# A change to a kernel

A Trainium2 kernel in raw Bass. Each change is traced through the code before it is run; then its result is given, and at the end why.

## The inputs

From the reference program:

~~~python
kernel_name = 'mk_macaron_d1_jaxref_r8_9c7f76'
~~~

The reference program's inputs, by name, type and shape:

~~~text
L0_attn_hidden_states: float32 [16, 256, 128]
L0_attn_attention_mask: int32 [4, 512]
L0_attn_Wk: float32 [128, 128]
L0_attn_bk: float32 [128]
L0_attn_Wka: float32 [128, 128]
L0_attn_bka: float32 [128]
L0_attn_Wv: float32 [128, 128]
L0_attn_bv: float32 [128]
L0_attn_gamma: float32 [128]
L0_attn_beta: float32 [128]
L0_ffn_w1_w: float32 [512, 128]
L0_ffn_w1_s: float32 [512]
L0_ffn_w2_w: float32 [512, 128]
L0_ffn_w2_s: float32 [512]
L0_ffn_h1_w: float32 [512, 512]
L0_ffn_h1_s: float32 [512]
L0_ffn_h2_w: float32 [512, 512]
L0_ffn_h2_s: float32 [512]
L0_ffn_w3_w: float32 [128, 512]
L0_ffn_w3_s: float32 [128]
~~~

## The kernel

This version passes the check below. Parts that the changes do not touch are left out, as marked.

~~~python
from contextlib import ExitStack
import concourse.bass as bass
from concourse import mybir
P = 128
F32 = mybir.dt.float32
F32R = mybir.dt.float32r
I32 = mybir.dt.int32
U16 = mybir.dt.uint16
ALU = mybir.AluOpType
ACT = mybir.ActivationFunctionType
AX_X = mybir.AxisListType.X
TOK = 512
SUB = TOK // P
ACT_Z = 2
EPS = 1e-5
WARM_UP = 10
VEC = {"s1": (0, 4), "s2": (4, 4), "sh1": (8, 4), "sh2": (12, 4), "s3": (16, 1),
       "gamma": (17, 1), "beta": (18, 1), "bk": (19, 1), "bka": (20, 1), "bv": (21, 1)}
NVEC = 22
START = {
    "PE": (
        "",
        "t p1.0 p1.1 p1.2 p1.3 flag:sum",
    ),
    "ACT": (
        "zwait z",
        "t bits:h1.3 tanh.0 bits:h2.0 tanh.1 high1.0 bits:h2.1 tanh.2 high1.1 bits:h2.3 tanh.3 high1.2 high1.3",
    ),
    "DVE": (
        "stats aggr veps bits:w1 norm",
        "bits:w2 vec:scales t bits:h1.0 bits:h1.1 bits:h1.2 gate.0 up.0 gate.1 up.1 bits:h2.2 gate.2 up.2 bits:w3 "
        "flag:raise flag:copy gate.3 up.3 low1.3 stats aggr veps",
    ),
}
FIRST_STEP = {
    "PE": "p2a.0 p2a.1 p2b.0 p2b.1 p2.2 p2.3 t p1.0 p1.1 p3.0 p1.2 p3.1 p1.3 p3.2 p3.3",
    "ACT": "gelu2.0 high2.0 gelu2.1 high2.1 1:zwait 1:z gelu2.2 high2.2 t gelu2.3 tanh.0 high2.3 tanh.1 high1.0 "
           "gelu3.0 high1.1 tanh.2 high3.0 gelu3.1 tanh.3 high1.2 high3.1 zwait z gelu3.2 high1.3 high3.2 gelu3.3 "
           "high3.3",
    "DVE": "low2.0 1:norm low2.1 low2.2 t stats low2.3 aggr veps gate.0 up.0 gate.1 up.1 low1.0 low1.1 gate.2 up.2 "
           "low3.0 gate.3 up.3 low1.2 norm low3.1 low1.3 low3.2 low3.3",
}
ORDER = {
    "PE": (
        "p2.0 p2.1 t p2.2 p1.0 p1.1 p2.3 a:t p1.2 p4 p1.3 a:keys p3.0 p3.1 dt a:logits p3.2 p3.3",
        "t p2.0 p2.1 p1.0 p1.1 p4 p2.2 a:values p2.3 b:t dt p1.2 p1.3 a:dt p3.0 b:keys p3.1 p3.2 p3.3 "
        "b:logits",
# ... lines 48 to 50 left out
    "ACT": (
        "gelu2.0 t high2.0 gelu2.1 high2.1 a:zwait gelu2.2 tanh.0 a:z high2.2 tanh.1 gelu2.3 a:t tanh.2 "
        "high1.0 zwait high2.3 high1.1 z tanh.3 high1.2 p4 a:keys gelu3.0 high1.3 high3.0 gelu3.1 a:logits "
        "high3.1 gelu3.2 gelu3.3 high3.2 high3.3",
        "t b:zwait gelu2.0 gelu2.1 b:z high2.0 tanh.0 high2.1 gelu2.2 p4 tanh.1 high2.2 gelu2.3 high1.0 b:t "
        "high1.1 high2.3 tanh.2 tanh.3 b:keys gelu3.0 high1.2 gelu3.1 high3.0 high3.1 high1.3 gelu3.2 "
        "high3.2 zwait gelu3.3 high3.3 b:logits z",
        "gelu2.0 p4 high2.0 gelu2.1 t high2.1 tanh.0 gelu2.2 high2.2 tanh.1 gelu2.3 high1.0 high2.3 high1.1 "
        "tanh.2 gelu3.0 high3.0 tanh.3 gelu3.1 high3.1 high1.2 gelu3.2 high3.2 high1.3 gelu3.3 zwait "
        "high3.3 z",
        "gelu2.0 t gelu2.1 high2.0 high2.1 tanh.0 gelu2.2 high2.2 gelu2.3 high2.3 tanh.1 tanh.2 high1.0 "
# ... lines 62 to 78 left out
POOL_FIRST = 3
AHEAD = {"stats": 2, "aggr": 2, "veps": 2, "norm": 2, "zwait": 2, "z": 2, "t": 1, "p1": 1, "tanh": 1, "gate": 1,
         "up": 1, "high1": 1, "low1": 1, "p4": -1, "dt": -1}
def macaron_block(nc, x, w1t, w2t, h1t, h2t, w3t, wkt, wkat, wvt, vecs, out, seq):
    D = wkt.shape[0]
    ntok = x.shape[1] // D * P
    HID = w1t.shape[1]
    MC = HID // P
    NT = ntok // TOK
    NB = ntok // P
    SCALE = float(D) ** -0.5
    assert D == P and TOK % seq == 0
    with ExitStack() as ctx:
        def sb(name, shape, dt=F32):
            return ctx.enter_context(nc.sbuf_tensor(name, shape, dt))
        def bank(name):
            return ctx.enter_context(nc.psum_tensor(name, [P, TOK], F32))
        def sem(name):
            return ctx.enter_context(nc.semaphore(name))
# ... lines 98 to 100 left out
        raw = {n: sb(f"raw_{n}", [P, k * m]) for n, (k, m) in names.items()}
        whi = {n: sb(f"hi_{n}", [P, k * m], F32R) for n, (k, m) in names.items()}
        wk = sb("wk", [P, D])
        wka = sb("wka", [P, D])
        wv = sb("wv", [P, D])
        ident = sb("ident", [P, P])
        seen = {(n, k): sb(f"seen_{n}_{k}", [P, HID]) for n, k in (("h1", 3), ("h2", 0), ("h2", 1), ("h2", 3))}
        z = sb("z", [P, TOK])
        xn_first = sb("xn_first", [P, TOK])
        xn_hi = sb("xn_hi", [P, TOK], F32R)
        xn_lo = sb("xn_lo", [P, TOK], F32R)
        tanh_b = [sb(f"tanh_{i}", [P, TOK]) for i in range(2)]
        gate_b = [sb(f"gate_{i}", [P, TOK]) for i in range(2)]
        full1 = [sb(f"full1_{i}", [P, TOK]) for i in range(2)]
        full23 = [sb(f"full23_{i}", [P, TOK]) for i in range(2)]
        act_hi = {n: sb(f"act{n}_hi", [P, MC, TOK], F32R) for n in (1, 2, 3)}
        act_lo = {n: sb(f"act{n}_lo", [P, MC, TOK], F32R) for n in (1, 2, 3)}
        delta = sb("delta", [P, TOK])
        adelta = sb("adelta", [P, TOK])
        h_t = sb("h_t", [P, TOK])
        keys = sb("keys", [P, TOK])
        kw = sb("kw", [P, TOK])
        csum = sb("csum", [P, TOK])
        rcsum = sb("rcsum", [P, TOK])
# ... lines 125 to 127 left out
        ones = sb("ones", [P, seq])
        vec = sb("vec", [P, NVEC])
        half = sb("half", [P, SUB])
        s1_half = sb("s1_half", [P, MC])
        s12_half = sb("s12_half", [P, MC])
        s3_half = sb("s3_half", [P, 1])
        bka_s = sb("bka_s", [P, 1])
        parts = [(n, k) for n in ("w1", "w2", "h1", "h2", "w3") for k in range(MC if n[0] == "h" else 1)]
        bits = sb("bits", [P, len(parts)])
        inexact = sb("inexact", [P, 1])
        flag_i = sb("flag_i", [P, 1], I32)
        stats = sb("stats", [P, SUB, 6])
        mv = sb("mv", [P, SUB, 2])
        veps = sb("veps", [P, SUB])
        fence = sb("fence", [P, 1])
        primed = sb("primed", [P, 1])
        neg_mean = sb("neg_mean", [P, SUB])
        rstd = sb("rstd", [P, SUB])
        nmr = sb("nmr", [P, SUB])
        gate_ps = [bank(f"gate_ps{i}") for i in range(2)]
        up_ps = [bank(f"up_ps{i}") for i in range(2)]
        hid_ps = [bank(f"hid_ps{i}") for i in range(2)]
        y_ps = bank("y_ps")
        xt_ps = bank("xt_ps")
        s_x0, s_x1t, s_xr, s_vec, s_w1, s_w2, s_w3, s_watt, s_out = (
            sem(n) for n in ("s_x0", "s_x1t", "s_xr", "s_vec", "s_w1", "s_w2", "s_w3", "s_watt", "s_out"))
        s_x0_half = sem("s_x0_half")
        s_h1 = [sem(f"s_h1_{k}") for k in range(MC)]
        s_h2 = [sem(f"s_h2_{k}") for k in range(MC)]
        s_const = sem("s_const")
        s_small = sem("s_small")
        s_whi = {n: sem(f"s_whi_{n}") for n in names}
        s_bits = sem("s_bits")
        s_inexact = sem("s_inexact")
        s_bn, s_mv, s_ve, s_pow, s_z, s_t = (sem(n) for n in ("s_bn", "s_mv", "s_ve", "s_pow", "s_z", "s_t"))
        s_nmr, s_za, s_t_half = sem("s_nmr"), sem("s_za"), sem("s_t_half")
        s_xhi, s_xlo = sem("s_xhi"), sem("s_xlo")
        s_fps = sem("s_fps")
        s_flag = sem("s_flag")
        s_gp, s_p1, s_tanh, s_gate, s_full1 = (sem(n) for n in ("s_gp", "s_p1", "s_tanh", "s_gate", "s_full1"))
        s_p = {n: sem(f"s_p{n}") for n in (2, 3)}
        s_gelu = {n: sem(f"s_gelu{n}") for n in (2, 3)}
        s_hi = {n: sem(f"s_hi{n}") for n in (1, 2, 3)}
        s_lo = {n: sem(f"s_lo{n}") for n in (1, 2, 3)}
        s_p4, s_delta, s_dt, s_x1 = (sem(n) for n in ("s_p4", "s_delta", "s_dt", "s_x1"))
        s_ht, s_key, s_keysb, s_att, s_kw, s_val = (
            sem(n) for n in ("s_ht", "s_key", "s_keysb", "s_att", "s_kw", "s_val"))
        s_cs, s_rc, s_wg, s_wgk, s_pool, s_adelta, s_at, s_x2 = (
            sem(n) for n in ("s_cs", "s_rc", "s_wg", "s_wgk", "s_pool", "s_adelta", "s_at", "s_x2"))
        def act_z(t):
            return 1 if isinstance(t, int) and t == 0 else ACT_Z
        def loaded(n, k):
            return {"w1": s_w1, "w2": s_w2, "w3": s_w3, "h1": s_h1[k], "h2": s_h2[k]}[n]
        def part(of, n, k):
            return of[n][:, k * HID:(k + 1) * HID]
        def col(name, m=0):
            return vec[:, VEC[name][0] + m:VEC[name][0] + m + 1]
        def wblk(parts, name, k, m):
            n = names[name][1]
            return parts[name][:, k * n + m * P:k * n + (m + 1) * P]
        def xblk(t, j):
            return x_sb[:, bass.ds(t * TOK + j * P, P)]
        def gate_home(T, m):
            return y_ps if isinstance(T, int) and (T, m) == (0, 2) else gate_ps[m % 2]
        def up_home(T, m):
            return hid_ps[1] if isinstance(T, int) and (T, m) == (0, 2) else up_ps[m % 2]
        def low_halves(n, k):
            return part(raw, n, k).bitcast(U16).rearrange("p (c two) -> p c two", two=2)[:, :, 0]
        block = ctx.enter_context(nc.Block())
        @block.sync
        def _(eng):
            def xload(t0, t1, s):
                eng.dma_start(x_sb[:, t0 * TOK:t1 * TOK], x[:, t0 * TOK:t1 * TOK]).then_inc(s, 16)
            eng.dma_start(x_sb[:, 0:TOK // 2], x[:, 0:TOK // 2]).then_inc(s_x0, 16)
            eng.dma_start(raw["w1"][:, :], w1t).then_inc(s_w1, 16)
            for k in (0, 2):
                eng.dma_start(part(raw, "h1", k), h1t[:, k * HID:(k + 1) * HID]).then_inc(s_h1[k], 16)
            xload(1, 2, s_x1t)
            for k in range(MC):
                eng.dma_start(part(raw, "h2", k), h2t[:, k * HID:(k + 1) * HID]).then_inc(s_h2[k], 16)
            eng.dma_start(raw["w3"][:, :], w3t).then_inc(s_w3, 16)
            eng.wait_ge(s_h2[MC - 1], 16)
            eng.wait_ge(s_w3, 16)
            xload(2, NT, s_xr)
            for dst, src in ((wk, wkt), (wka, wkat), (wv, wvt)):
                eng.dma_start(dst[:, :], src).then_inc(s_watt, 16)
            with eng.Fori(0, NT) as t:
                eng.wait_ge(s_x1, t + (NT + 1))
                eng.dma_start(out[:, bass.ds(t * TOK, TOK)],
                              x_sb[:, bass.ds(t * TOK + NT * TOK, TOK)]).then_inc(s_out, 16)
            eng.wait_ge(s_out, 16 * NT)
        @block.gpsimd
        def _(eng):
            for s in (s_adelta, s_x2, s_wgk, s_za):
                eng.sem_inc(s, 1)
            eng.memset(ident[:, :], 0.0).then_inc(s_const, 1)
            eng.memset(ones[:, :], 1.0).then_inc(s_const, 1)
            eng.memset(half[:, :], -0.5).then_inc(s_const, 1)
            eng.wait_ge(s_const, 3)
            eng.affine_select(out=ident[:, :], in_=ident[:, :], compare_op=ALU.not_equal, fill=1.0,
                              base=0, pattern=[[-1, P]], channel_multiplier=1).then_inc(s_const, 1)
            def norm(n):
                eng.wait_ge(s_ve, n + 1)
                eng.wait_ge(s_za, n + 1)
                eng.tensor_tensor(rstd[:, :], veps[:, :], half[:, :], ALU.pow).then_inc(s_pow, 1)
                eng.wait_ge(s_pow, n + 1)
                eng.tensor_tensor(nmr[:, :], neg_mean[:, :], rstd[:, :], ALU.mult).then_inc(s_nmr, 1)
            def hi(n, k):
                eng.wait_ge(loaded(n, k), 16)
                eng.tensor_copy(part(whi, n, k), part(raw, n, k)).then_inc(s_whi[n], 1)
            def low1(m):
                eng.wait_ge(s_hi[1], m + 1)
                eng.tensor_tensor(act_lo[1][:, m, :], full1[m % 2][:, :], act_hi[1][:, m, :].bitcast(F32),
                                  ALU.subtract).then_inc(s_lo[1], 1)
            norm(0)
            for k in range(MC):
                hi("h1", k)
            hi("w1", 0)
            hi("w2", 0)
            hi("h2", 0)
            for m in range(POOL_FIRST):
                low1(m)
                hi("h2", m + 1)
            norm(1)
            hi("w3", 0)
            with eng.Fori(2, 3 * NT) as n:
                norm(n)
        GROUP, ATT = 3, 2
        FIRST = 2
        LOOPS = NT // ATT
        assert FIRST + GROUP * LOOPS + 2 == 2 * NT
        def schedule(engine, emit, start):
            def step(i, order, L):
                for item in order.split():
                    which, _, stage = item.rpartition(":")
                    stage, _, chunk = stage.partition(".")
                    chunk = int(chunk) if chunk else None
                    if which in ("hi", "bits", "flag", "vec"):
                        emit(which, chunk, stage, L)
                    elif which.isdigit():
                        emit(stage, chunk, int(which), L)
                    elif which and L is not None:
                        emit("att_" + stage, chunk, ATT * L + "ab".index(which), L)
                    elif not which:
                        t = i + AHEAD.get(stage, 0)
                        if not isinstance(t, int) or 0 <= t < 2 * NT:
                            emit(stage, chunk, t, L)
            eng, orders = {"PE": nc.tensor, "ACT": nc.scalar, "DVE": nc.vector}[engine], ORDER[engine]
            if start:
                step(-2, START[engine][0], None)
                step(-1, START[engine][1], None)
                return
            step(0, FIRST_STEP[engine], None)
            for i in range(1, FIRST):
                step(i, orders[GROUP], None)
            with eng.Fori(0, LOOPS) as L:
                for s in range(GROUP):
                    step(GROUP * L + (FIRST + s), orders[s], L)
            for i in range(2 * NT - 2, 2 * NT + 1):
                step(i, orders[GROUP], None)
        class Uses:
            def __init__(self, start, per_loop):
                self.n, self.per_loop, self.loop_base = start, per_loop, None
            def peek(self, L):
                if L is not None and self.loop_base is None:
                    self.loop_base = self.n
                if L is None and self.loop_base is not None:
                    assert self.n == self.loop_base + self.per_loop
                    self.n, self.loop_base = self.n + (LOOPS - 1) * self.per_loop, None
                return self.n if L is None else L * self.per_loop + self.n
            def next(self, L):
                n = self.peek(L)
                self.n += 1
                return n
        @block.tensor
        def _(eng):
            def products(ps, blocks, done, general, first=True, last=True):
                seq_ = []
                for name, k, m, hi, lo in blocks:
                    for a, ready in (hi, lo):
                        if general:
                            seq_.append((wblk(raw, name, k, m), a.bitcast(F32), ready))
                        else:
                            seq_.append((wblk(whi, name, k, m), a, ready))
                for n, (w, a, ready) in enumerate(seq_):
                    if ready is not None:
                        eng.wait_ge(*ready)
                    mm = eng.matmul(ps, w, a, start=(first and n == 0), stop=(last and n == len(seq_) - 1))
                if done is not None:
                    mm.then_inc(done, 1)
            def layer(n, T, k, wait):
                c = MC * T + k + 1
                return ((act_hi[n][:, k, :], (s_hi[n], c) if wait else None),
                        (act_lo[n][:, k, :], (s_lo[n], c) if wait else None))
            def transpose4(dst, src, done, js=range(SUB)):
                for j in js:
                    mm = eng.transpose(dst[:, j * P:(j + 1) * P], src[:, j * P:(j + 1) * P], ident[:, :])
                mm.then_inc(done, 1)
            def p1(T, m, general):
                c = MC * T + m
                if isinstance(T, int) and T == 1 and m == 0:
                    eng.wait_ge(s_whi["w1"], 1)
                    eng.wait_ge(s_whi["w2"], 1)
                if isinstance(T, int) and (T, m) == (1, 0):
                    eng.wait_ge(s_full1, 1)
                else:
                    eng.wait_ge(s_full1, c - 1)
                hi, lo = (xn_hi[:, :], (s_xhi, T + 1)), (xn_lo[:, :], (s_xlo, T + 1))
                if m > 0:
                    hi, lo = (hi[0], None), (lo[0], None)
                products(gate_ps[m % 2][:, :], [("w1", 0, m, hi, lo)], s_gp, general)
                products(up_ps[m % 2][:, :], [("w2", 0, m, (hi[0], None), (lo[0], None))], s_p1, general)
            def p1_first(m):
                if m == 0:
                    eng.wait_ge(s_w1, 16)
                    eng.wait_ge(s_w2, 16)
                    eng.wait_ge(s_xhi, 1)
                    eng.wait_ge(s_xlo, 1)
                if m == 3:
                    eng.wait_ge(s_full1, 2)
                eng.matmul(gate_home(0, m)[:, :], wblk(raw, "w1", 0, m), xn_first[:, :], start=True,
                           stop=True).then_inc(s_gp, 1)
                eng.matmul(up_home(0, m)[:, :], wblk(raw, "w2", 0, m), xn_first[:, :], start=True,
                           stop=True).then_inc(s_p1, 1)
            def p23(n, T, m, general, ks=range(MC)):
                prev, w = (1, "h1") if n == 2 else (2, "h2")
                first, last = ks[0] == 0, ks[-1] == MC - 1
                if isinstance(T, int) and T == 0 and m == 0 and first:
                    eng.wait_ge(s_whi[w], MC)
                if isinstance(T, int) and (n, T, m) == (2, 0, 1) and first:
                    eng.wait_ge(s_full1, 3)
                if not first:
                    pass
                elif n == 2 and m < 2:
                    if not (isinstance(T, int) and T == 0):
                        eng.wait_ge(s_gelu[3], MC * T - MC + m + 3)
                elif n == 3 and m < 2:
                    eng.wait_ge(s_gelu[2], MC * T + m + 3)
                else:
                    eng.wait_ge(s_gelu[n], MC * T + m - 1)
                products(hid_ps[m % 2][:, :], [(w, k, m, *layer(prev, T, k, wait=(m == 0))) for k in ks],
                         s_p[n] if last else None, general, first, last)
            def flag_sum():
                eng.wait_ge(s_inexact, 1)
                eng.matmul(hid_ps[0][0:1, 0:1], inexact[:, 0:1], ones[:, 0:1], start=True, stop=True).then_inc(s_fps, 1)
            def stages(general, transposed, xt_reader):
                norms = Uses(transposed, GROUP + ATT)
                last = {"xt": xt_reader, "y": [(s_gate, 3)], "inside": False}
                def free(bank, reader):
                    for s, n in last[bank]:
                        eng.wait_ge(s, n)
                    last[bank] = [reader]
                def emit(stage, chunk, t, L):
                    if L is not None and not last["inside"]:
                        last.update(xt=[(s_xlo, GROUP * L + FIRST), (s_adelta, ATT * L + 1)],
                                    y=[(s_x1, GROUP * L + (FIRST - 1)), (s_x2, ATT * L + 1)], inside=True)
                    if L is None and last["inside"]:
                        last.update(xt=[(s_xlo, 2 * NT - 1), (s_adelta, NT + 1)],
                                    y=[(s_x1, 2 * NT - 3), (s_x2, NT + 1)], inside=False)
                    if stage == "flag":
                        flag_sum()
                    elif stage == "p1" and isinstance(t, int) and t == 0:
                        p1_first(chunk)
                    elif stage == "p1":
                        p1(t, chunk, general)
                    elif stage in ("p2a", "p2b"):
                        p23(2, t, chunk, general, range(0, 2) if stage == "p2a" else range(2, MC))
                    elif stage in ("p2", "p3"):
                        p23(int(stage[1]), t, chunk, general)
                    elif stage in ("t", "att_t"):
                        n = norms.next(L)
                        eng.wait_ge(s_z, n + 1)
                        eng.wait_ge(s_za, n + 2)
                        free("xt", (s_xlo if stage == "t" else s_ht, t + 1))
                        if isinstance(t, int) and t == 0:
                            transpose4(xt_ps, z, s_t, range(0, SUB // 2))
                            transpose4(y_ps, z, s_t_half, range(SUB // 2, SUB))
                        else:
                            transpose4(xt_ps, z, s_t)
                    elif stage == "p4":
                        if isinstance(t, int) and t == 0:
                            eng.wait_ge(s_whi["w3"], 1)
                        free("y", (s_delta, t + 1))
                        products(y_ps[:, :], [("w3", k, 0, *layer(3, t, k, wait=True)) for k in range(MC)],
                                 s_p4, general)
                    elif stage == "dt":
                        free("y", (s_x1, t + 1))
                        transpose4(y_ps, delta, s_dt)
                    elif stage == "att_keys":
                        free("xt", (s_keysb, t + 1))
                        eng.wait_ge(s_watt, 48)
                        eng.matmul(xt_ps[:, :], wk[:, :], h_t[:, :], start=True, stop=True).then_inc(s_key, 1)
                    elif stage == "att_logits":
                        free("xt", (s_kw, t + 1))
                        eng.matmul(xt_ps[:, :], wka[:, :], keys[:, :], start=True, stop=True).then_inc(s_att, 1)
                    elif stage == "att_values":
                        free("xt", (s_adelta, t + 2))
                        eng.matmul(xt_ps[:, :], wv[:, :], h_t[:, :], start=True, stop=True).then_inc(s_val, 1)
                    elif stage == "att_dt":
                        eng.wait_ge(s_adelta, t + 2)
                        free("y", (s_x2, t + 2))
                        transpose4(y_ps, adelta, s_at)
                return emit
            eng.wait_ge(s_const, 4)
            for _ in range(WARM_UP):
                eng.matmul(y_ps[0:1, 0:seq], ones[:, 0:1], ones[:, :], start=True, stop=True)
            schedule("PE", stages(False, 0, []), True)
            with eng.register("flag") as flag:
                eng.wait_ge(s_flag, 1)
                eng.reg_load(flag, flag_i[0:1, 0:1])
                with eng.If_eq(flag, 0):
                    schedule("PE", stages(False, 1, [(s_xhi, 1), (s_xlo, 1)]), False)
                with eng.Else():
                    schedule("PE", stages(True, 1, [(s_xhi, 1), (s_xlo, 1)]), False)
        @block.scalar
        def _(eng):
            eng.dma_start(x_sb[:, TOK // 2:TOK], x[:, TOK // 2:TOK]).then_inc(s_x0_half, 16)
            eng.dma_start(raw["w2"][:, :], w2t).then_inc(s_w2, 16)
            eng.dma_start(vec[:, :], vecs).then_inc(s_vec, 16)
            for k in (1, 3):
                eng.dma_start(part(raw, "h1", k), h1t[:, k * HID:(k + 1) * HID]).then_inc(s_h1[k], 16)
            eng.wait_ge(s_const, 3)
            eng.activation(primed[:, :], half[:, 0:1], ACT.Gelu)
            def hi(n, k):
                eng.wait_ge(loaded(n, k), 16)
                eng.activation(part(whi, n, k), part(raw, n, k), ACT.Copy).then_inc(s_whi[n], 1)
            def tanh(T, m):
                c = MC * T + m
                if isinstance(T, int) and c == 0:
                    eng.wait_ge(s_small, 4)
                eng.wait_ge(s_gp, c + 1)
                if not (isinstance(T, int) and c < 2):
                    eng.wait_ge(s_gate, c - 1)
                eng.activation(tanh_b[m % 2][:, :], gate_home(T, m)[:, :], ACT.Tanh,
                               scale=s1_half[:, m:m + 1]).then_inc(s_tanh, 1)
            def high1(T, m):
                eng.wait_ge(s_full1, MC * T + m + 1)
                eng.activation(act_hi[1][:, m, :], full1[m % 2][:, :], ACT.Copy).then_inc(s_hi[1], 1)
            def gelu(n, T, m):
                eng.wait_ge(s_p[n], MC * T + m + 1)
                if n == 2 and m < 2:
                    if not (isinstance(T, int) and T == 0):
                        eng.wait_ge(s_lo[3], MC * T - MC + m + 3)
                elif n == 3 and m < 2:
                    eng.wait_ge(s_lo[2], MC * T + m + 3)
                else:
                    eng.wait_ge(s_lo[n], MC * T + m - 1)
                eng.activation(full23[m % 2][:, :], hid_ps[m % 2][:, :], ACT.Gelu,
                               scale=col("sh1" if n == 2 else "sh2", m)).then_inc(s_gelu[n], 1)
            def high23(n, T, m):
                eng.wait_ge(s_gelu[n], MC * T + m + 1)
                eng.activation(act_hi[n][:, m, :], full23[m % 2][:, :], ACT.Copy).then_inc(s_hi[n], 1)
            def or_bits(n, k):
                eng.wait_ge(loaded(n, k), 16)
                q = parts.index((n, k))
                eng.activation(seen[n, k][:, :], low_halves(n, k), ACT.Copy, accum_out=bits[:, q:q + 1]).then_inc(s_bits, 1)
            def z_blocks(t):
                for j in range(act_z(t)):
                    zz = eng.activation(z[:, j * P:(j + 1) * P], xblk(t, j), ACT.Identity, bias=nmr[:, j:j + 1],
                                        scale=rstd[:, j:j + 1])
                zz.then_inc(s_za, 1)
            norms, z_norms = Uses(0, GROUP + ATT), Uses(0, GROUP + ATT)
            def emit(stage, chunk, t, L):
                if stage == "hi":
                    hi(t, chunk or 0)
                elif stage == "bits":
                    or_bits(t, chunk or 0)
                elif stage == "tanh":
                    tanh(t, chunk)
                elif stage == "high1":
                    high1(t, chunk)
                elif stage in ("zwait", "att_zwait"):
                    n = z_norms.next(L)
                    eng.wait_ge(s_nmr, n + 1)
                    if not isinstance(n, int) or n > 0:
                        eng.wait_ge(s_t, n)
                elif stage in ("z", "att_z"):
                    z_blocks(t)
                elif stage in ("gelu2", "gelu3"):
                    gelu(int(stage[-1]), t, chunk)
                elif stage in ("high2", "high3"):
                    high23(int(stage[-1]), t, chunk)
                elif stage == "p4":
                    eng.wait_ge(s_p4, t + 1)
                    eng.activation(delta[:, :], y_ps[:, :], ACT.Copy, scale=s3_half[:, 0:1]).then_inc(s_delta, 1)
                elif stage == "t":
                    eng.wait_ge(s_t, norms.next(L) + 1)
                    if isinstance(t, int) and t == 0:
                        eng.activation(xn_first[:, 0:TOK // 2], xt_ps[:, 0:TOK // 2], ACT.Copy).then_inc(s_xhi, 1)
                    else:
                        eng.activation(xn_hi[:, :], xt_ps[:, :], ACT.Copy).then_inc(s_xhi, 1)
                elif stage == "att_t":
                    eng.wait_ge(s_t, norms.next(L) + 1)
                    eng.activation(h_t[:, :], xt_ps[:, :], ACT.Identity, bias=col("beta"),
                                   scale=col("gamma")).then_inc(s_ht, 1)
                elif stage == "att_keys":
                    eng.wait_ge(s_key, t + 1)
                    eng.wait_ge(s_wgk, t + 1)
                    eng.activation(keys[:, :], xt_ps[:, :], ACT.Identity, bias=col("bk")).then_inc(s_keysb, 1)
                elif stage == "att_logits":
                    eng.wait_ge(s_att, t + 1)
                    eng.activation(kw[:, :], xt_ps[:, :], ACT.Exp, bias=bka_s[:, 0:1],
                                   scale=SCALE).then_inc(s_kw, 1)
            schedule("ACT", emit, True)
            schedule("ACT", emit, False)
        @block.vector
        def _(eng):
            def scales():
                eng.wait_ge(s_vec, 16)
                eng.tensor_scalar(s1_half[:, :], vec[:, 0:MC], 0.5, None, ALU.mult).then_inc(s_small, 1)
                eng.tensor_scalar(s3_half[:, :], col("s3"), 0.5, None, ALU.mult).then_inc(s_small, 1)
                eng.tensor_scalar(bka_s[:, :], col("bka"), SCALE, None, ALU.mult).then_inc(s_small, 1)
                eng.wait_ge(s_small, 3)
                eng.tensor_tensor(s12_half[:, :], s1_half[:, :], vec[:, 4:4 + MC], ALU.mult).then_inc(s_small, 1)
            def or_bits(n, k):
                eng.wait_ge(loaded(n, k), 16)
                q = parts.index((n, k))
                eng.tensor_reduce(bits[:, q:q + 1], low_halves(n, k), AX_X, ALU.max).then_inc(s_bits, 1)
            def raise_flag():
                eng.wait_ge(s_bits, len(parts))
                eng.tensor_reduce(inexact[:, :], bits[:, :], AX_X, ALU.max).then_inc(s_inexact, 1)
            def copy_flag():
                eng.wait_ge(s_fps, 1)
                eng.tensor_copy(flag_i[0:1, :], hid_ps[0][0:1, 0:1]).then_inc(s_flag, 1)
            def norm_stats(t):
                for j in range(SUB):
                    if isinstance(t, int) and (t, j) == (0, SUB // 2):
                        eng.wait_ge(s_x0_half, 16)
                    eng.bn_stats(stats[:, j, :], xblk(t, j)).then_inc(s_bn, 1)
            def norm_aggr(n):
                eng.wait_ge(s_bn, SUB * n + SUB)
                eng.memset(fence[:, :], 0.0)
                for j in range(SUB):
                    eng.bn_aggr(mv[:, j, :], stats[:, j, :]).then_inc(s_mv, 1)
            def norm_veps(n, a, b):
                eng.wait_ge(s_mv, SUB * n + SUB)
                eng.tensor_scalar(neg_mean[:, :], mv[:, :, 0], -1.0, None, ALU.mult)
                eng.tensor_scalar(veps[:, :], mv[:, :, 1], a, b, ALU.mult, ALU.add).then_inc(s_ve, 1)
            def norm_apply(n, t):
                if isinstance(n, int) and n == 0:
                    eng.wait_ge(s_pow, 1)
                else:
                    eng.wait_ge(s_nmr, n + 1)
                    eng.wait_ge(s_t, n)
                for j in range(act_z(t), SUB):
                    zz = eng.tensor_scalar(z[:, j * P:(j + 1) * P], xblk(t, j), mv[:, j, 0:1], rstd[:, j:j + 1],
                                           ALU.subtract, ALU.mult)
                zz.then_inc(s_z, 1)
            def gate(T, m):
                c = MC * T + m
                eng.wait_ge(s_tanh, c + 1)
                if not (isinstance(T, int) and c < 2):
                    eng.wait_ge(s_full1, c - 1)
                eng.scalar_tensor_tensor(gate_b[m % 2][:, :], tanh_b[m % 2][:, :], 1.0, gate_home(T, m)[:, :],
                                         ALU.add, ALU.mult).then_inc(s_gate, 1)
            def up(T, m):
                c = MC * T + m
                eng.wait_ge(s_gate, c + 1)
                eng.wait_ge(s_p1, c + 1)
                if not (isinstance(T, int) and c < 2):
                    eng.wait_ge(s_lo[1], c - 1)
                eng.scalar_tensor_tensor(full1[m % 2][:, :], up_home(T, m)[:, :], s12_half[:, m:m + 1],
                                         gate_b[m % 2][:, :], ALU.mult, ALU.mult).then_inc(s_full1, 1)
            def low(n, T, m):
                eng.wait_ge(s_hi[n], MC * T + m + 1)
                if n == 1 and isinstance(T, int) and T == 0:
                    eng.wait_ge(s_lo[1], POOL_FIRST)
                full = full1 if n == 1 else full23
                eng.tensor_tensor(act_lo[n][:, m, :], full[m % 2][:, :], act_hi[n][:, m, :].bitcast(F32),
                                  ALU.subtract).then_inc(s_lo[n], 1)
            def batches():
                return [slice(b * seq, (b + 1) * seq) for b in range(TOK // seq)]
            norms = {stage: Uses(0, GROUP + ATT) for stage in ("aggr", "veps", "norm")}
            x2_adds = Uses(0, ATT)
            def emit(stage, chunk, t, L):
                if stage == "bits":
                    or_bits(t, chunk or 0)
                elif stage == "flag":
                    (raise_flag if t == "raise" else copy_flag)()
                elif stage == "vec":
                    scales()
                elif stage == "stats":
                    if L is None and t == 0:
                        eng.wait_ge(s_x0, 16)
                    elif L is None and t == 1:
# ... lines 613 to 626 left out
                    norm_veps(norms["veps"].next(L), 1.0, EPS)
                elif stage == "att_veps":
                    norm_veps(norms["veps"].next(L), 1.0 + EPS, EPS * EPS)
# ... lines 630 to 674 left out
                                             ALU.add, ALU.mult).then_inc(s_adelta, 1)
                elif stage == "att_dt":
                    x2_adds.next(L)
                    eng.wait_ge(s_at, t + 1)
                    eng.tensor_tensor(x_sb[:, bass.ds(t * TOK + NT * TOK, TOK)], x_sb[:, bass.ds(t * TOK, TOK)],
                                      y_ps[:, :], ALU.add).then_inc(s_x2, 1)
            schedule("DVE", emit, True)
            schedule("DVE", emit, False)
def kernel(**inputs):
    import numpy as _np
    import concourse.bacc as _bacc
    from concourse import mybir as _mybir
    from concourse.bass_utils import run_bass_kernel_spmd as _run
    def get(n):
        return _np.asarray(inputs[n])
    X = get("L0_attn_hidden_states")
    nb, seq, D = X.shape
    def blocks(a):
        return _np.ascontiguousarray(a.reshape(-1, P, a.shape[1]).transpose(1, 0, 2).reshape(P, -1))
    arrays = {"x": blocks(X.reshape(nb * seq, D))}
    for n, src in (("w1t", "L0_ffn_w1_w"), ("w2t", "L0_ffn_w2_w"), ("h1t", "L0_ffn_h1_w"), ("h2t", "L0_ffn_h2_w"),
                   ("w3t", "L0_ffn_w3_w"), ("wkt", "L0_attn_Wk"), ("wkat", "L0_attn_Wka"), ("wvt", "L0_attn_Wv")):
        arrays[n] = blocks(get(src).T)
    cols = [get(f"L0_ffn_{n}_s").reshape(-1, P).T for n in ("w1", "w2", "h1", "h2", "w3")]
    cols += [get(f"L0_attn_{n}").reshape(1, P).T for n in ("gamma", "beta", "bk", "bka", "bv")]
    arrays["vecs"] = _np.ascontiguousarray(_np.concatenate(cols, axis=1))
    nc = _bacc.Bacc("TRN2", target_bir_lowering=False, num_devices=1)
    args = [nc.dram_tensor(n, a.shape, _mybir.dt.from_np(a.dtype), kind="ExternalInput").ap()
            for n, a in arrays.items()]
    out = nc.dram_tensor("out", arrays["x"].shape, F32, kind="ExternalOutput").ap()
    macaron_block(nc, *args, out, seq)
    r = _run(nc, [arrays], core_ids=[0])
    return r.results[0]["out"].reshape(P, -1, D).transpose(1, 0, 2).reshape(nb, seq, D)
~~~

## The check

Each version is built for the chip and then run in the instruction-level simulator with its race detector on. The run must end, and the outputs must be finite and agree with the reference within bounds. A version can fail by a data race, a semaphore race, a deadlock, NaN or inf, wrong values, a read of memory that it has not written, or a refusal by the build. The simulator fills memory that was never written with NaN and refuses most reads of bytes that still belong to an earlier tile. The race detector takes semaphore waits and drains, with what follows from them, as order. Queue order serves between TensorE's matmuls and transposes, except in the row-tile case below; on another engine it does not order a compute instruction's write after an earlier compute instruction's read, whatever the distance. It also counts as data races, when nothing orders them, two engines on one PSUM bank and 32-partition quadrant, reads included; two matmuls from different row tiles of one tiling mode into one bank and quadrant; and two Pool instructions in which different Q7 cores both read or both write the same 16 partitions, the cores being counted from each operand's start partition. A wait on an engine's compute instruction covers its earlier compute instructions. Most reads of SBUF or PSUM bytes last written under another tensor's name are refused, padding included.

## Change 1, to the kernel above

~~~diff
--- before.py
+++ after.py
@@ -13,32 +13,32 @@
 SUB = TOK // P
 ACT_Z = 2
 EPS = 1e-5
-WARM_UP = 10
+WARM_UP = 7
 VEC = {"s1": (0, 4), "s2": (4, 4), "sh1": (8, 4), "sh2": (12, 4), "s3": (16, 1),
        "gamma": (17, 1), "beta": (18, 1), "bk": (19, 1), "bka": (20, 1), "bv": (21, 1)}
 NVEC = 22
 START = {
     "PE": (
         "",
-        "t p1.0 p1.1 p1.2 p1.3 flag:sum",
+        "t p1.0 p1.1 flag:sum1 p1.2 p1.3",
     ),
     "ACT": (
         "zwait z",
-        "t bits:h1.3 tanh.0 bits:h2.0 tanh.1 high1.0 bits:h2.1 tanh.2 high1.1 bits:h2.3 tanh.3 high1.2 high1.3",
+        "t bits:h1.3 bits:h1.2 tanh.0 bits:h2.0 tanh.1 zwait z high1.0 tanh.2 high1.1 tanh.3 high1.2 1:t high1.3",
     ),
     "DVE": (
         "stats aggr veps bits:w1 norm",
-        "bits:w2 vec:scales t bits:h1.0 bits:h1.1 bits:h1.2 gate.0 up.0 gate.1 up.1 bits:h2.2 gate.2 up.2 bits:w3 "
-        "flag:raise flag:copy gate.3 up.3 low1.3 stats aggr veps",
+        "bits:w2 vec:scales t bits:h1.0 bits:h1.1 stats aggr veps flag:raise1 gate.0 up.0 flag:copy1 gate.1 up.1 "
+        "norm gate.2 up.2 gate.3 up.3 1:t low1.3",
     ),
 }
+SECOND_LAYER = "p2a.0 t p2a.1 p2b.0 p2b.1 p2c.0 p2c.1 p1.0 p2d.0 p2d.1 p2.2 p1.1 flag:sum2 p2.3"
 FIRST_STEP = {
-    "PE": "p2a.0 p2a.1 p2b.0 p2b.1 p2.2 p2.3 t p1.0 p1.1 p3.0 p1.2 p3.1 p1.3 p3.2 p3.3",
-    "ACT": "gelu2.0 high2.0 gelu2.1 high2.1 1:zwait 1:z gelu2.2 high2.2 t gelu2.3 tanh.0 high2.3 tanh.1 high1.0 "
-           "gelu3.0 high1.1 tanh.2 high3.0 gelu3.1 tanh.3 high1.2 high3.1 zwait z gelu3.2 high1.3 high3.2 gelu3.3 "
-           "high3.3",
-    "DVE": "low2.0 1:norm low2.1 low2.2 t stats low2.3 aggr veps gate.0 up.0 gate.1 up.1 low1.0 low1.1 gate.2 up.2 "
-           "low3.0 gate.3 up.3 low1.2 norm low3.1 low1.3 low3.2 low3.3",
+    "PE": "p1.2 p3.0 p3.1 p1.3 p3.2 p3.3",
+    "ACT": "bits:h2.1 tanh.0 gelu2.0 high2.0 gelu2.1 high2.1 high1.0 gelu2.2 tanh.1 high2.2 high1.1 gelu2.3 high2.3 "
+           "tanh.2 gelu3.0 high1.2 high3.0 tanh.3 gelu3.1 high3.1 high1.3 zwait z gelu3.2 high3.2 gelu3.3 high3.3",
+    "DVE": "bits:h2.2 gate.0 up.0 low2.0 bits:h2.3 low2.1 low1.0 bits:w3 flag:raise2 low2.2 flag:copy2 gate.1 up.1 "
+           "low1.1 low2.3 stats gate.2 up.2 aggr veps low3.0 low1.2 gate.3 up.3 low3.1 norm low1.3 low3.2 low3.3",
 }
 ORDER = {
     "PE": (
@@ -104,7 +104,6 @@
         wka = sb("wka", [P, D])
         wv = sb("wv", [P, D])
         ident = sb("ident", [P, P])
-        seen = {(n, k): sb(f"seen_{n}_{k}", [P, HID]) for n, k in (("h1", 3), ("h2", 0), ("h2", 1), ("h2", 3))}
         z = sb("z", [P, TOK])
         xn_first = sb("xn_first", [P, TOK])
         xn_hi = sb("xn_hi", [P, TOK], F32R)
@@ -115,6 +114,8 @@
         full23 = [sb(f"full23_{i}", [P, TOK]) for i in range(2)]
         act_hi = {n: sb(f"act{n}_hi", [P, MC, TOK], F32R) for n in (1, 2, 3)}
         act_lo = {n: sb(f"act{n}_lo", [P, MC, TOK], F32R) for n in (1, 2, 3)}
+        act_hi["second"] = sb("act1_hi_second", [P, MC, TOK], F32R)
+        act_lo["second"] = sb("act1_lo_second", [P, MC, TOK], F32R)
         delta = sb("delta", [P, TOK])
         adelta = sb("adelta", [P, TOK])
         h_t = sb("h_t", [P, TOK])
@@ -134,8 +135,8 @@
         bka_s = sb("bka_s", [P, 1])
         parts = [(n, k) for n in ("w1", "w2", "h1", "h2", "w3") for k in range(MC if n[0] == "h" else 1)]
         bits = sb("bits", [P, len(parts)])
-        inexact = sb("inexact", [P, 1])
-        flag_i = sb("flag_i", [P, 1], I32)
+        inexact = sb("inexact", [P, 2])
+        flag_i = sb("flag_i", [P, 2], I32)
         stats = sb("stats", [P, SUB, 6])
         mv = sb("mv", [P, SUB, 2])
         veps = sb("veps", [P, SUB])
@@ -144,6 +145,7 @@
         neg_mean = sb("neg_mean", [P, SUB])
         rstd = sb("rstd", [P, SUB])
         nmr = sb("nmr", [P, SUB])
+        seen = {("h1", 2): h_t, ("h1", 3): keys, ("h2", 0): kw, ("h2", 1): delta}
         gate_ps = [bank(f"gate_ps{i}") for i in range(2)]
         up_ps = [bank(f"up_ps{i}") for i in range(2)]
         hid_ps = [bank(f"hid_ps{i}") for i in range(2)]
@@ -157,7 +159,7 @@
         s_const = sem("s_const")
         s_small = sem("s_small")
         s_whi = {n: sem(f"s_whi_{n}") for n in names}
-        s_bits = sem("s_bits")
+        s_bits = {n: sem(f"s_bits_{n}") for n in names}
         s_inexact = sem("s_inexact")
         s_bn, s_mv, s_ve, s_pow, s_z, s_t = (sem(n) for n in ("s_bn", "s_mv", "s_ve", "s_pow", "s_z", "s_t"))
         s_nmr, s_za, s_t_half = sem("s_nmr"), sem("s_za"), sem("s_t_half")
@@ -174,6 +176,8 @@
             sem(n) for n in ("s_ht", "s_key", "s_keysb", "s_att", "s_kw", "s_val"))
         s_cs, s_rc, s_wg, s_wgk, s_pool, s_adelta, s_at, s_x2 = (
             sem(n) for n in ("s_cs", "s_rc", "s_wg", "s_wgk", "s_pool", "s_adelta", "s_at", "s_x2"))
+        def first_act(T):
+            return "second" if isinstance(T, int) and T == 1 else 1
         def act_z(t):
             return 1 if isinstance(t, int) and t == 0 else ACT_Z
         def loaded(n, k):
@@ -200,9 +204,9 @@
                 eng.dma_start(x_sb[:, t0 * TOK:t1 * TOK], x[:, t0 * TOK:t1 * TOK]).then_inc(s, 16)
             eng.dma_start(x_sb[:, 0:TOK // 2], x[:, 0:TOK // 2]).then_inc(s_x0, 16)
             eng.dma_start(raw["w1"][:, :], w1t).then_inc(s_w1, 16)
-            for k in (0, 2):
-                eng.dma_start(part(raw, "h1", k), h1t[:, k * HID:(k + 1) * HID]).then_inc(s_h1[k], 16)
+            eng.dma_start(part(raw, "h1", 0), h1t[:, 0:HID]).then_inc(s_h1[0], 16)
             xload(1, 2, s_x1t)
+            eng.dma_start(part(raw, "h1", 2), h1t[:, 2 * HID:3 * HID]).then_inc(s_h1[2], 16)
             for k in range(MC):
                 eng.dma_start(part(raw, "h2", k), h2t[:, k * HID:(k + 1) * HID]).then_inc(s_h2[k], 16)
             eng.dma_start(raw["w3"][:, :], w3t).then_inc(s_w3, 16)
@@ -240,15 +244,17 @@
                 eng.tensor_tensor(act_lo[1][:, m, :], full1[m % 2][:, :], act_hi[1][:, m, :].bitcast(F32),
                                   ALU.subtract).then_inc(s_lo[1], 1)
             norm(0)
+            eng.wait_ge(s_z, 1)
             for k in range(MC):
                 hi("h1", k)
             hi("w1", 0)
             hi("w2", 0)
+            norm(1)
             hi("h2", 0)
             for m in range(POOL_FIRST):
                 low1(m)
-                hi("h2", m + 1)
-            norm(1)
+            for k in range(1, MC):
+                hi("h2", k)
             hi("w3", 0)
             with eng.Fori(2, 3 * NT) as n:
                 norm(n)
@@ -256,7 +262,7 @@
         FIRST = 2
         LOOPS = NT // ATT
         assert FIRST + GROUP * LOOPS + 2 == 2 * NT
-        def schedule(engine, emit, start):
+        def schedule(engine, emit, part):
             def step(i, order, L):
                 for item in order.split():
                     which, _, stage = item.rpartition(":")
@@ -273,9 +279,12 @@
                         if not isinstance(t, int) or 0 <= t < 2 * NT:
                             emit(stage, chunk, t, L)
             eng, orders = {"PE": nc.tensor, "ACT": nc.scalar, "DVE": nc.vector}[engine], ORDER[engine]
-            if start:
+            if part == "start":
                 step(-2, START[engine][0], None)
                 step(-1, START[engine][1], None)
+                return
+            if part == "second":
+                step(0, SECOND_LAYER, None)
                 return
             step(0, FIRST_STEP[engine], None)
             for i in range(1, FIRST):
@@ -317,8 +326,9 @@
                     mm.then_inc(done, 1)
             def layer(n, T, k, wait):
                 c = MC * T + k + 1
-                return ((act_hi[n][:, k, :], (s_hi[n], c) if wait else None),
-                        (act_lo[n][:, k, :], (s_lo[n], c) if wait else None))
+                a = first_act(T) if n == 1 else n
+                return ((act_hi[a][:, k, :], (s_hi[n], c) if wait else None),
+                        (act_lo[a][:, k, :], (s_lo[n], c) if wait else None))
             def transpose4(dst, src, done, js=range(SUB)):
                 for j in js:
                     mm = eng.transpose(dst[:, j * P:(j + 1) * P], src[:, j * P:(j + 1) * P], ident[:, :])
@@ -367,12 +377,16 @@
                     eng.wait_ge(s_gelu[n], MC * T + m - 1)
                 products(hid_ps[m % 2][:, :], [(w, k, m, *layer(prev, T, k, wait=(m == 0))) for k in ks],
                          s_p[n] if last else None, general, first, last)
-            def flag_sum():
-                eng.wait_ge(s_inexact, 1)
-                eng.matmul(hid_ps[0][0:1, 0:1], inexact[:, 0:1], ones[:, 0:1], start=True, stop=True).then_inc(s_fps, 1)
+            def flag_sum(layers):
+                eng.wait_ge(s_inexact, layers)
+                if layers == 2:
+                    eng.wait_ge(s_gate, 3)
+                home = hid_ps[0] if layers == 1 else y_ps
+                eng.matmul(home[0:1, 0:1], inexact[:, layers - 1:layers], ones[:, 0:1], start=True,
+                           stop=True).then_inc(s_fps, 1)
             def stages(general, transposed, xt_reader):
                 norms = Uses(transposed, GROUP + ATT)
-                last = {"xt": xt_reader, "y": [(s_gate, 3)], "inside": False}
+                last = {"xt": xt_reader, "y": [(s_flag, 2)], "inside": False}
                 def free(bank, reader):
                     for s, n in last[bank]:
                         eng.wait_ge(s, n)
@@ -385,13 +399,13 @@
                         last.update(xt=[(s_xlo, 2 * NT - 1), (s_adelta, NT + 1)],
                                     y=[(s_x1, 2 * NT - 3), (s_x2, NT + 1)], inside=False)
                     if stage == "flag":
-                        flag_sum()
+                        flag_sum(int(t[-1]))
                     elif stage == "p1" and isinstance(t, int) and t == 0:
                         p1_first(chunk)
                     elif stage == "p1":
                         p1(t, chunk, general)
-                    elif stage in ("p2a", "p2b"):
-                        p23(2, t, chunk, general, range(0, 2) if stage == "p2a" else range(2, MC))
+                    elif stage in ("p2a", "p2b", "p2c", "p2d"):
+                        p23(2, t, chunk, general, ["abcd".index(stage[-1])])
                     elif stage in ("p2", "p3"):
                         p23(int(stage[1]), t, chunk, general)
                     elif stage in ("t", "att_t"):
@@ -431,14 +445,20 @@
             eng.wait_ge(s_const, 4)
             for _ in range(WARM_UP):
                 eng.matmul(y_ps[0:1, 0:seq], ones[:, 0:1], ones[:, :], start=True, stop=True)
-            schedule("PE", stages(False, 0, []), True)
+            schedule("PE", stages(False, 0, []), "start")
             with eng.register("flag") as flag:
                 eng.wait_ge(s_flag, 1)
                 eng.reg_load(flag, flag_i[0:1, 0:1])
                 with eng.If_eq(flag, 0):
-                    schedule("PE", stages(False, 1, [(s_xhi, 1), (s_xlo, 1)]), False)
+                    schedule("PE", stages(False, 1, [(s_xhi, 1), (s_xlo, 1)]), "second")
                 with eng.Else():
-                    schedule("PE", stages(True, 1, [(s_xhi, 1), (s_xlo, 1)]), False)
+                    schedule("PE", stages(True, 1, [(s_xhi, 1), (s_xlo, 1)]), "second")
+                eng.wait_ge(s_flag, 2)
+                eng.reg_load(flag, flag_i[0:1, 1:2])
+                with eng.If_eq(flag, 0):
+                    schedule("PE", stages(False, 2, [(s_xlo, 2)]), "rest")
+                with eng.Else():
+                    schedule("PE", stages(True, 2, [(s_xlo, 2)]), "rest")
         @block.scalar
         def _(eng):
             eng.dma_start(x_sb[:, TOK // 2:TOK], x[:, TOK // 2:TOK]).then_inc(s_x0_half, 16)
@@ -462,7 +482,7 @@
                                scale=s1_half[:, m:m + 1]).then_inc(s_tanh, 1)
             def high1(T, m):
                 eng.wait_ge(s_full1, MC * T + m + 1)
-                eng.activation(act_hi[1][:, m, :], full1[m % 2][:, :], ACT.Copy).then_inc(s_hi[1], 1)
+                eng.activation(act_hi[first_act(T)][:, m, :], full1[m % 2][:, :], ACT.Copy).then_inc(s_hi[1], 1)
             def gelu(n, T, m):
                 eng.wait_ge(s_p[n], MC * T + m + 1)
                 if n == 2 and m < 2:
@@ -480,7 +500,7 @@
             def or_bits(n, k):
                 eng.wait_ge(loaded(n, k), 16)
                 q = parts.index((n, k))
-                eng.activation(seen[n, k][:, :], low_halves(n, k), ACT.Copy, accum_out=bits[:, q:q + 1]).then_inc(s_bits, 1)
+                eng.activation(seen[n, k][:, :], low_halves(n, k), ACT.Copy, accum_out=bits[:, q:q + 1]).then_inc(s_bits[n], 1)
             def z_blocks(t):
                 for j in range(act_z(t)):
                     zz = eng.activation(z[:, j * P:(j + 1) * P], xblk(t, j), ACT.Identity, bias=nmr[:, j:j + 1],
@@ -528,8 +548,8 @@
                     eng.wait_ge(s_att, t + 1)
                     eng.activation(kw[:, :], xt_ps[:, :], ACT.Exp, bias=bka_s[:, 0:1],
                                    scale=SCALE).then_inc(s_kw, 1)
-            schedule("ACT", emit, True)
-            schedule("ACT", emit, False)
+            schedule("ACT", emit, "start")
+            schedule("ACT", emit, "rest")
         @block.vector
         def _(eng):
             def scales():
@@ -542,13 +562,18 @@
             def or_bits(n, k):
                 eng.wait_ge(loaded(n, k), 16)
                 q = parts.index((n, k))
-                eng.tensor_reduce(bits[:, q:q + 1], low_halves(n, k), AX_X, ALU.max).then_inc(s_bits, 1)
-            def raise_flag():
-                eng.wait_ge(s_bits, len(parts))
-                eng.tensor_reduce(inexact[:, :], bits[:, :], AX_X, ALU.max).then_inc(s_inexact, 1)
-            def copy_flag():
-                eng.wait_ge(s_fps, 1)
-                eng.tensor_copy(flag_i[0:1, :], hid_ps[0][0:1, 0:1]).then_inc(s_flag, 1)
+                eng.tensor_reduce(bits[:, q:q + 1], low_halves(n, k), AX_X, ALU.max).then_inc(s_bits[n], 1)
+            def raise_flag(layers):
+                known = ("w1", "w2", "h1") if layers == 1 else ("h2", "w3")
+                for n in known:
+                    eng.wait_ge(s_bits[n], sum(q == n for q, _ in parts))
+                upto = sum(q in ("w1", "w2", "h1") for q, _ in parts) if layers == 1 else len(parts)
+                eng.tensor_reduce(inexact[:, layers - 1:layers], bits[:, 0:upto], AX_X,
+                                  ALU.max).then_inc(s_inexact, 1)
+            def copy_flag(layers):
+                eng.wait_ge(s_fps, layers)
+                home = hid_ps[0] if layers == 1 else y_ps
+                eng.tensor_copy(flag_i[0:1, layers - 1:layers], home[0:1, 0:1]).then_inc(s_flag, 1)
             def norm_stats(t):
                 for j in range(SUB):
                     if isinstance(t, int) and (t, j) == (0, SUB // 2):
@@ -593,7 +618,8 @@
                 if n == 1 and isinstance(T, int) and T == 0:
                     eng.wait_ge(s_lo[1], POOL_FIRST)
                 full = full1 if n == 1 else full23
-                eng.tensor_tensor(act_lo[n][:, m, :], full[m % 2][:, :], act_hi[n][:, m, :].bitcast(F32),
+                a = first_act(T) if n == 1 else n
+                eng.tensor_tensor(act_lo[a][:, m, :], full[m % 2][:, :], act_hi[a][:, m, :].bitcast(F32),
                                   ALU.subtract).then_inc(s_lo[n], 1)
             def batches():
                 return [slice(b * seq, (b + 1) * seq) for b in range(TOK // seq)]
@@ -603,7 +629,7 @@
                 if stage == "bits":
                     or_bits(t, chunk or 0)
                 elif stage == "flag":
-                    (raise_flag if t == "raise" else copy_flag)()
+                    (raise_flag if t[:-1] == "raise" else copy_flag)(int(t[-1]))
                 elif stage == "vec":
                     scales()
                 elif stage == "stats":
@@ -678,8 +704,8 @@
                     eng.wait_ge(s_at, t + 1)
                     eng.tensor_tensor(x_sb[:, bass.ds(t * TOK + NT * TOK, TOK)], x_sb[:, bass.ds(t * TOK, TOK)],
                                       y_ps[:, :], ALU.add).then_inc(s_x2, 1)
-            schedule("DVE", emit, True)
-            schedule("DVE", emit, False)
+            schedule("DVE", emit, "start")
+            schedule("DVE", emit, "rest")
 def kernel(**inputs):
     import numpy as _np
     import concourse.bacc as _bacc
~~~

### Trace

1. The diff in order.
 - `WARM_UP` becomes 7. START, FIRST_STEP and the new SECOND_LAYER reorder PE, ACT and DVE.
 - The four `seen` tensors go; `seen` now aliases h_t, keys, kw and delta.
 - `act_hi/act_lo["second"]` appear. `inexact` and `flag_i` get two columns. `s_bits` becomes five semaphores.
 - `first_act` is added. The h1.2 load moves behind x1t.
 - Pool gains a wait on `s_z`, runs norm(1) earlier, and does the h2 copies after low1.
 - `schedule` takes a part. `layer`, `high1` and `low` use `first_act`.
 - `flag_sum(layers)` uses hid_ps[0] or y_ps. p2a to p2d each cover one k.
 - PE branches twice on the flag register. `raise_flag` and `copy_flag` take a layer.

2. Sizes. `FIRST + GROUP*LOOPS + 2 == 2*NT` with LOOPS=NT/2 gives NT=8. HID=512 and MC=4, so h_t `[P, 512]` fits a part. SBUF grows by 16 KiB and loses 8 KiB. The printed tensors come to roughly 190 KiB against about 208 KiB. Semaphores grow by 4.

3. Flag coverage. ACT computes h1.3, h1.2, h2.0, h2.1. DVE computes w1, w2, h1.0, h1.1, h2.2, h2.3, w3. That is all 11, and each key ACT uses is in `seen`. raise1 waits s_bits w1≥1, w2≥1, h1≥4 and reads columns 0:6. ACT's h2.0 may write at that time, but to column 6, which is disjoint. raise2 waits h2≥4, w3≥1 and reads all 11. Each wait equals the full number of increments, so the mixed ACT/DVE increments cannot meet it early.

4. Does an alias of `seen` clash with its real use? ACT writes h_t, keys and kw in START and delta in FIRST_STEP. The real writers are also ACT: att_t after `s_t`, att_keys after `s_key`, att_logits after `s_att`, p4 after `s_p4`. Those PE completions follow ACT increments made after the bits instructions, such as s_za or s_hi[3]. The writes are ordered and the scratch values are never read.

5. PSUM for flag 1. sum1 writes hid_ps[0] after p1.1; p1.2 goes to y_ps and hid_ps[1]. copy1 reads hid_ps[0], and PE does `wait_ge(s_flag, 1)` before p2a.0 writes it. p2a.1 has ks=[0], so `first` is true and `s_full1`≥3 frees hid_ps[1] from up(0,2).

6. PSUM for flag 2. sum2 writes y_ps. Its last readers are tanh(0,2) and gate(0,2), and `wait_ge(s_gate, 3)` covers both, since gate waits on s_tanh. copy2 reads it, and PE waits `s_flag`≥2 before any p4. flag_i column 0 is loaded while column 1 may be written; the bytes are disjoint.

7. Split accumulation. p2a.0 starts hid_ps[0] and p2a.1 starts hid_ps[1]. t uses xt_ps and p1.0 uses gate_ps[0]/up_ps[0], so no start flag hits an open bank. Only p2d has last=True and increments s_p[2]. m=0 waits s_hi[1]/s_lo[1]≥k+1, and m=1 follows it on PE for every k.

8. Is the first-layer activation overwritten early? high1(1,0) now runs before p2.2 and p2.3 of T=0 finish. It writes act_hi["second"], while `layer(1, 0, k)` reads act_hi[1]. PE for T=1 picks "second" through the same `first_act`. T=2 returns to buffer 1: high1(2,m) waits s_full1, hence s_p1 of p1(2,m), issued after all p2 of T=0 on PE. Symbolic T starts at 2, so it never means the second buffer.

9. Norm(1)'s stats, aggr and veps moved before the gates.
 - bn_stats(1) overwrites stats after `s_mv`≥4 was waited.
 - bn_aggr(1) overwrites mv read by norm_apply(0); the `s_small`≥3 wait in scales sits on a later DVE instruction and covers it.
 - neg_mean was read by Pool; DVE's t follows PE transposes that waited s_za≥2, hence s_nmr≥1. Its own wait is in the lines left out, but it consumes those transposes.
 - Pool rewrites rstd after s_ve≥2 and s_za≥2, which cover DVE's and ACT's reads.
 - z(1) blocks 0 and 1 wait s_t≥1. Blocks 2 and 3 are read by the s_t_half transposes, whose result DVE's t(0) takes before norm(1); that wait is in unseen lines too.

10. Deadlock walk, START. DVE reaches veps (s_ve=2) and raise1 without ACT beyond bits h1.2/h1.3. Pool's norm(1) follows the h1, w1, w2 copies and gives s_nmr=2. PE's sum1 gives s_fps=1. DVE does gate.0, up.0, copy1, gate.1, up.1; p1.3 needs s_full1≥2, which up.1 gives. ACT's zwait passes and high1.0 gives s_hi[1]=1. Pool low1(0) gives s_lo[1]=1. p2a.0 passes.
 PE t(1) needs s_z≥2 and s_za≥3: norm after up.1 and z before high1.0 give them. ACT 1:t gets s_t=2 and DVE 1:t gives s_xlo=2. high1.3 and low1.3 then reach 4.

11. Second layer. p1.0 needs s_full1≥1, s_xhi≥2, s_xlo≥2: met. gate_ps[0] and up_ps[0] were last read for m=0, since m=2 had y_ps/hid_ps[1]. ACT's tanh.0 waits s_gp≥5, issued before p2d.0; gelu2.0 then meets s_p[2]≥1, and p2.2 meets s_gelu[2]≥1. p1.1 needs s_full1≥4, already given.
 sum2 needs raise2, behind gate.0, up.0, low2.0, low2.1, low1.0. Those need p1.0, p2d.0, p2d.1 and ACT high1.0, all issued before sum2. low2.2 before copy2 needs p2.2, also before sum2. No cycle.

12. Rest. p1.2 needs s_full1≥5 (up(1,0)). p3.0 needs s_gelu[2]≥3 and s_lo[2] up to 4. low2.3 follows gate.1 and up.1, needing p1.1, and high2.3, needing p2.3; both are past. tanh.2 uses p1.2, before p3.0. tanh.3 uses p1.3, issued after p3.1. gelu3.0 needs s_lo[2]≥3 and gelu3.1 needs 4. norm index 2 needs s_ve≥3 and s_za≥3: met.

13. Counts. PE Uses start at 0, 1, 2 for the three parts, matching t(0), t(1), t(2). `xt_reader=[(s_xlo, 2)]` covers ACT's read if DVE's xlo follows xn_hi, which its subtraction requires. ACT: t n=0, 1:t n=1, next n=2. The symbolic loops are unchanged.

14. Values. The first layer of T=0 uses the raw w1 and w2 under no flag; its second layer and p1.0/p1.1 of T=1 use h1, w1, w2, judged by flag 1. The rest is judged by the maximum over all parts. The register is reloaded and compared directly, without a kept expression.

15. Apart from the lines left out, DVE's t waits among them, every place closes on printed lines. The riskiest new access is high1(1,0) beside unfinished p2 of T=0, closed by `act_hi[first_act(T)]`. The expectation is that the version passes; the residual risk lies in the unseen lines and the second use of the flag register.

Verdict before the run: it passes the check (chance of passing: 84 in 100).

### Result

The version passed the check.

## Why change 1 passed

A near version failed with a data race:

~~~text
RaceCondition: Single-core race (core 0)
WRITE(act1_hi) without proper synchronization with prior op READ(act1_hi) which is PE instruction #45, but this WRITE is only synchronized with PE instructions through #44.
Prior Instruction I-235 :  PE Matmult wait:S[s_gelu2]>=1 out=[dt.float32@hid_ps0_set:[[512, 128], [1, 512]]] in=[dt.float32r@act1_hi_set:[[2048, 128], [1, 512]], dt.float32r@hi_h1_set+256:[[2048, 128], [1, 128]]] start_tensor_calc=True stop_tensor_calc=False tile_size=(128, 128) tile_position=(0, 0) 
[cut]
~~~

From that version to this one (the hunks that bear on the fault; 2 others are left out):

~~~diff
--- before.py
+++ after.py
@@ -116,4 +115,6 @@
         act_hi = {n: sb(f"act{n}_hi", [P, MC, TOK], F32R) for n in (1, 2, 3)}
         act_lo = {n: sb(f"act{n}_lo", [P, MC, TOK], F32R) for n in (1, 2, 3)}
+        act_hi["second"] = sb("act1_hi_second", [P, MC, TOK], F32R)
+        act_lo["second"] = sb("act1_lo_second", [P, MC, TOK], F32R)
         delta = sb("delta", [P, TOK])
         adelta = sb("adelta", [P, TOK])
@@ -175,4 +177,6 @@
         s_cs, s_rc, s_wg, s_wgk, s_pool, s_adelta, s_at, s_x2 = (
             sem(n) for n in ("s_cs", "s_rc", "s_wg", "s_wgk", "s_pool", "s_adelta", "s_at", "s_x2"))
+        def first_act(T):
+            return "second" if isinstance(T, int) and T == 1 else 1
         def act_z(t):
             return 1 if isinstance(t, int) and t == 0 else ACT_Z
@@ -323,6 +327,7 @@
             def layer(n, T, k, wait):
                 c = MC * T + k + 1
-                return ((act_hi[n][:, k, :], (s_hi[n], c) if wait else None),
-                        (act_lo[n][:, k, :], (s_lo[n], c) if wait else None))
+                a = first_act(T) if n == 1 else n
+                return ((act_hi[a][:, k, :], (s_hi[n], c) if wait else None),
+                        (act_lo[a][:, k, :], (s_lo[n], c) if wait else None))
             def transpose4(dst, src, done, js=range(SUB)):
                 for j in js:
@@ -478,5 +483,5 @@
             def high1(T, m):
                 eng.wait_ge(s_full1, MC * T + m + 1)
-                eng.activation(act_hi[1][:, m, :], full1[m % 2][:, :], ACT.Copy).then_inc(s_hi[1], 1)
+                eng.activation(act_hi[first_act(T)][:, m, :], full1[m % 2][:, :], ACT.Copy).then_inc(s_hi[1], 1)
             def gelu(n, T, m):
                 eng.wait_ge(s_p[n], MC * T + m + 1)
@@ -614,5 +619,6 @@
                     eng.wait_ge(s_lo[1], POOL_FIRST)
                 full = full1 if n == 1 else full23
-                eng.tensor_tensor(act_lo[n][:, m, :], full[m % 2][:, :], act_hi[n][:, m, :].bitcast(F32),
+                a = first_act(T) if n == 1 else n
+                eng.tensor_tensor(act_lo[a][:, m, :], full[m % 2][:, :], act_hi[a][:, m, :].bitcast(F32),
                                   ALU.subtract).then_inc(s_lo[n], 1)
             def batches():
~~~

The riskiest place is the first-layer activation of block 1, written while block 0's second layer still runs. SECOND_LAYER issues p1.0 before "p2.2" and "p2.3", so ACT reaches high1(1, 0) early. Its `s_full1`≥5 rests on p1.0. The latest p2 product that ACT has waited for is p2d.1, through gelu2.1's `s_p[2]`≥2. Nothing holds it behind p2.2, which reads all four chunks of `act_hi[1]`.

The near version wrote `act_hi[1]` there. Its message names READ(act1_hi) by I-235, with `S[s_gelu2]>=1`, output hid_ps0, start True and weights `hi_h1_set+256`. That is p2.2 of block 0 at k=0. The write is known only through PE #44, which fits p2d.1, the product just before. The writer is not printed; likely it is high1(1, 0).

Here `act_hi[first_act(T)][:, m, :]` sends the write to "second", and `layer` and `low` choose the same buffer. high1(2, m) returns to `act_hi[1]` only after p1 of block 2, issued after p2.3 of block 0. The rule is the check's: of that engine's own compute instructions, a wait covers only that instruction and the earlier ones. PE #45 is a later one, as the message says. The `seen` aliases stay ordered because ACT's real writes follow PE completions that depend on the earlier ACT work.

On a chip. No chip run of this version is shown, and a pass in the simulator leaves that open.

The trace in hindsight. The forecast was right. Step 8 decided it: it set high1(1,0) against the unfinished p2.2 and p2.3, and closed it with `first_act`, the very race of the near version. Step 2 is false: "The printed tensors come to roughly 190 KiB". The printed allocations come to about 150 KiB; x_sb's allocation is left out, and with its 32 KiB, inferred from the column indices at NT=8, the sum is about 182 KiB, without whatever else the left-out lines allocate. The build accepted the space. Step 1 is loose on Pool: the copies of h2 chunks 1 to 3 now come behind all the low1 calls, while `hi("h2", 0)` still comes before them. Step 9 rested on left-out DVE t waits, and step 13 on its subtraction. The pass settles both for the simulator, together with step 15's doubt about the second use of the flag register on the path taken; whether both general branches ran is not shown.

To carry over. When a reordering starts the next block's producer before the last consumers of the current block, compare the newest consumer instruction its waits cover with the last one that reads the buffer. If a second buffer closes the gap, check that every writer and reader selects it for the same block.
